# A change to a kernel

A Trainium2 kernel in raw Bass. Each change is traced through the code before it is run; then its result is given, and at the end why.

## The inputs

From the reference program:

~~~python
kernel_name = 'mk_hybrid_d1_jaxref_r8_0af0e0'
~~~

The reference program's inputs, by name, type and shape:

~~~text
L0_attn_a_x: float32 [2, 2048, 128]
L0_attn_a_w_a: float32 [128, 128]
L0_attn_a_w_x: float32 [128, 128]
L0_attn_a_w_out: float32 [128, 64]
L0_attn_a_mat_v_real: float32 [64, 64]
L0_attn_a_mat_v_imag: float32 [64, 64]
L0_attn_a_last_hidden_real: float32 [64]
L0_attn_a_last_hidden_imag: float32 [64]
L0_attn_b_W_qkv: float32 [384, 128]
L0_attn_b_W_out: float32 [128, 128]
L0_ffn_norm_weight: float32 [128]
L0_ffn_router_weight: float32 [16, 128]
L0_ffn_router_bias: float32 [16]
L0_ffn_fc1_weight: float32 [16, 512, 128]
L0_ffn_fc1_bias: float32 [16, 512]
L0_ffn_fc2_weight: float32 [16, 128, 512]
L0_ffn_fc2_bias: float32 [16, 128]
~~~

## The kernel

This version passes the check below. Parts that the changes do not touch are left out, as marked.

~~~python
from contextlib import ExitStack
import concourse.bass as bass
from concourse import mybir
F32 = mybir.dt.float32
BF16 = mybir.dt.bfloat16
F16 = mybir.dt.float16
I32 = mybir.dt.int32
U32 = mybir.dt.uint32
ALU = mybir.AluOpType
ACT = mybir.ActivationFunctionType
AX = mybir.AxisListType
P = 128
EPS = 1e-5
class Count:
    def __init__(self, engine, sem):
        self.engine, self.sem, self.n = engine, sem, 0
    def did(self, instruction):
        instruction.then_inc(self.sem, 1)
        self.n += 1
    def settle(self):
        self.engine.wait_ge(self.sem, self.n)
    def step(self, instruction):
        self.did(instruction)
        self.settle()
def build(nc, x, wa, wx, wo, vr, vi, vrT, viT, h0r, h0i, wqkvT, woutT, nw, rwT, rb, f1T, f1b, f2T, f2b, out):
    NB, LT, D = x.shape
    INNER = vr.shape[0]
    NTOK = NB * LT
    NT = NTOK // P
    TPG = 4
    NG = NT // TPG
    GW = TPG * P
    NK = LT // GW
    LEVELS = LT.bit_length() - 1
    NE = rwT.shape[1]
    NF = f1T.shape[2]
    FT = NF // P
    CAP = NTOK // NE
# ... lines 39 to 44 left out
    with ExitStack() as ctx:
        def sb(name, shape, dt=F32):
            return ctx.enter_context(nc.sbuf_tensor(name, shape, dt))
        def sem(name):
            return ctx.enter_context(nc.semaphore(name))
        ps = ctx.enter_context(nc.psum_tensor("ps", [P, 8, GW], F32))
        xs = sb("xs", [P, NT, D])
        xT = sb("xT", [P, NTOK])
        tb = sb("tb", [P, NT, TW])
        tbf = tb[:, :, :].rearrange("p a b -> p (a b)")
        ident = sb("ident", [P, P])
        ones = sb("ones", [P, P])
# ... lines 57 to 59 left out
        stage = sb("stage", [P, 2 * TPG, D])
# ... lines 61 to 71 left out
        def carve(n):
            off[0] += n
            return arena[:, off[0] - n:off[0]]
# ... lines 75 to 77 left out
        XC = carve(2 * (LT + 1)).rearrange("p (c t) -> p c t", c=2)
# ... lines 79 to 83 left out
        MB = tbf[:, 3600:3600 + 3 * 2 * D].rearrange("p (i b d) -> p i b d", i=3, b=NB)
# ... lines 85 to 93 left out
        before = sb("before", [P, P], F16)
# ... lines 95 to 101 left out
        tk = sb("tk", [P, 16])
# ... lines 103 to 105 left out
        zero = tbf[:, 3000:3000 + TPG * AW]
        off[0] = 0
        L = carve(GW)
        cnt = carve(GW)
        csg = carve(GW)
        exs = carve(GW)
        lesum = carve(2 * NE)
        rinv = carve(NT)
        smx = carve(NT)
        gt, eq = (carve(GW // 2).bitcast(F16) for _ in range(2))
        cs16, cd16 = (carve(GW // 2).bitcast(F16) for _ in range(2))
        acc1 = arena[:, off[0]:off[0] + NT * AW].rearrange("p (t w) -> p t w", w=AW)
        G16 = carve(NE * CAP // 2).bitcast(F16).rearrange("p (e s) -> p e s", e=NE)
        RX = 4
        XE = carve(RX * 2 * TW).rearrange("p (r h w) -> p r h w", r=RX, h=2)
        xeT = carve(2 * CAP).rearrange("p (r s) -> p r s", r=2)
        hT = carve(2 * FT * CAP).rearrange("p (r f s) -> p r f s", r=2, f=FT)
        yv = carve(2 * 2 * AW).rearrange("p (r h w) -> p r h w", r=2, h=2)
# ... lines 124 to 152 stand in the diff
        zeroed, tab_stored, cnt_stored, seg_in = sem("zeroed"), sem("tab_stored"), sem("cnt_stored"), sem("seg_in")
        xe_in = [sem(f"xe_in{r}") for r in range(RX)]
        scattered = [sem(f"scattered{i}") for i in range(2)]
        acc_in = [sem(f"acc_in{g}") for g in range(NG)]
        logit_prod, logit_T, logit_ready, exp_in, exped, tab_ready = (sem(n) for n in ("logit_prod", "logit_T", "logit_ready", "exp_in", "exped", "tab_ready"))
        counted, totalled = sem("counted"), sem("totalled")
        cand_ready, cnt_ready, seg16, seg_diff, onehot, slots_ready, idx_ready = (
            sem(n) for n in ("cand_ready", "cnt_ready", "seg16", "seg_diff", "onehot", "slots_ready", "idx_ready"))
        xe_T, xeT_ready, h_prod, h_ready, y_prod, y_ready, x_ready = (
            sem(n) for n in ("xe_T", "xeT_ready", "h_prod", "h_ready", "y_prod", "y_ready", "x_ready"))
        NR = 32
        BITS = 10
        NCOUNT = NR + 2
        x_in = [sem(f"x_in{g}") for g in range(NG)]
        wab_in, inv_in, wo_in, h0_in = sem("wab_in"), sem("inv_in"), sem("wo_in"), sem("h0_in")
        w_in = sem("w_in")
        stored = sem("stored")
        consts = sem("consts")
        dstep, pstep, gstep = sem("dstep"), sem("pstep"), sem("gstep")
        vp_ready, root_ready = sem("vp_ready"), sem("root_ready")
        normed, transposed, xT_ready = sem("normed"), sem("transposed"), sem("xT_ready")
        nw_sq, nw_norm, nw_Y, nw_Z, nw_X, nw_new = (sem(s) for s in ("nw_sq", "nw_norm", "nw_Y", "nw_Z", "nw_X", "nw_new"))
        bd_ready, mt_prod, mt_ready = sem("bd_ready"), sem("mt_prod"), sem("mt_ready")
        projected, squared, mag_ready, rooted, proj_used = (sem(s) for s in ("projected", "squared", "mag_ready", "rooted", "proj_used"))
        u_ready, u_used, s_ready = sem("u_ready"), sem("u_used"), sem("s_ready")
        lev_ready, raw_ready = sem("lev_ready"), sem("raw_ready")
        ao_ready, x1_ready = sem("ao_ready"), sem("x1_ready")
# ... lines 180 to 185 left out
        def _(sp):
            for t, src in ((RT[0:64, 0:64], vrT), (RT[64:128, 64:128], vrT), (RT[0:64, 64:128], viT), (RT[64:128, 0:64], viT),
                           (Rm[0:64, 0:64], vr), (Rm[64:128, 64:128], vr), (Rm[0:64, 64:128], vi), (Rm[64:128, 0:64], vi)):
                sp.dma_start(t, src).then_inc(inv_in, 16)
# ... lines 190 to 200 left out
            sp.wait_ge(consts, 2)
# ... lines 202 to 207 left out
            sp.dma_start(wqkv[:, :, :], wqkvT.rearrange("d (i n) -> d i n", i=3)).then_inc(wb_in, 16)
            sp.dma_start(wou[:, :], woutT).then_inc(wb_in, 16)
            sp.wait_ge(consts, 2)
# ... lines 211 to 221 left out
            def feed(f):
                sp.wait_ge(x1_ready if f == 0 else x3_ready, NG)
# ... lines 224 to 243 left out
            for g in range(NG):
                b, k = divmod(g, NK)
                sp.wait_ge(x_ready, NG + g + 1)
                sp.dma_start(out[b, k * GW:(k + 1) * GW, :].rearrange("(t p) d -> p t d", p=P),
                             xs[:, g * TPG:(g + 1) * TPG, :]).then_inc(stored, 16)
            sp.wait_ge(stored, 16 * NG)
        @block.gpsimd
        def _(pool):
            G = Count(pool, gstep)
# ... lines 253 to 255 left out
            for t, fill in ((ident[:, :], 1.0),):
                pool.affine_select(out=t, in_=t, compare_op=ALU.not_equal, fill=fill, base=0,
                                   pattern=[[-1, P]], channel_multiplier=1).then_inc(consts, 1)
            pool.memset(zero, 0.0)
            pool.memset(MB, 0.0)
            pool.memset(rwp[:, :, :], 0.0).then_inc(consts, 1)
            pool.wait_ge(consts, 2)
            G.did(pool.memset(same[:, :], 0.0))
            G.did(pool.memset(ione[:, 0:31], 1))
            G.did(pool.memset(ione[:, 31:32], 0))
            G.did(pool.memset(ish[:, 31:32], 0))
            G.did(pool.iota(ish[:, 0:31].bitcast(I32), [[-1, 31]], base=30, channel_multiplier=0))
            G.did(pool.iota(srow[:, :], [[1, CAP]], base=0, channel_multiplier=0, allow_small_or_imprecise_dtypes=True))
            G.step(pool.iota(scol[:, :], [[P, 2]], base=0, channel_multiplier=1, allow_small_or_imprecise_dtypes=True))
            for d in range(-(NCH - 1), NCH):
                G.step(pool.affine_select(out=same[:, :], in_=same[:, :], compare_op=ALU.not_equal, fill=1.0, base=-NE * d,
                                          pattern=[[-1, P]], channel_multiplier=1))
            G.did(pool.affine_select(out=before[:, :], in_=same[:, :], compare_op=ALU.is_gt, fill=0.0, base=0,
                                     pattern=[[1, P]], channel_multiplier=-1))
# ... lines 275 to 287 stand in the diff
            A = av
            for lv in range(1, LEVELS):
                n = LT >> lv
                B = lev[:, :, lo:lo + n]
                lo += n
                t1 = xT[:, 0:2 * n].rearrange("p (c t) -> p c t", c=2)
                t2 = xT[:, 2 * n:4 * n].rearrange("p (c t) -> p c t", c=2)
                even, odd = A[:, :, 0::2], A[:, :, 1::2]
                G.did(pool.tensor_tensor(t1, odd[:, 0:1, :].to_broadcast([P, 2, n]), even, ALU.mult))
                G.step(pool.tensor_tensor(t2, odd[:, 1:2, :].to_broadcast([P, 2, n]), even, ALU.mult))
                pool.tensor_tensor(B[:, 0, :], t1[:, 0, :], t2[:, 1, :], ALU.subtract).then_inc(lev_ready, 1)
                pool.tensor_tensor(B[:, 1, :], t1[:, 1, :], t2[:, 0, :], ALU.add).then_inc(lev_ready, 1)
                pool.wait_ge(lev_ready, 2 * lv)
                A = B
            def feed(f):
                pool.wait_ge(tab_stored, 16 * 4 * (f + 1))
                pool.wait_ge(zeroed, 16 * NG * 4)
# ... lines 305 to 316 left out
                for e in range(NE):
                    if e + RX - 1 < NE:
                        gather(e + RX - 1)
                    pool.wait_ge(y_ready, f * NE + e + 1)
                    if f * NE + e >= 2:
                        pool.wait_ge(scattered[e % 2], 32 * ((f * NE + e) // 2))
                    for h in range(2):
                        i = h * NE + e
                        pool.indirect_dma_start(out=acc[f][e % 2], out_offset=bass.IndirectOffsetOnAxis(ap=idx[:, i:i + 1], axis=0),
# ... lines 326 to 333 stand in the diff
            act.wait_ge(inv_in, 16 * 8)
            nc.scalar.activation(Zm[:, :], Rm[:, :], ACT.Square, accum_out=nrm[:, 0:1]).then_inc(nw_sq, 1)
            def root(run):
                act.wait_ge(vp_ready, run + 1)
                nc.scalar.activation(s_rt, s_vp, ACT.Sqrt).then_inc(root_ready, 1)
            def keep_xT(run, n, g):
                act.wait_ge(transposed, run * NG + n + 1)
                nc.scalar.activation(xT[:, g * GW:(g + 1) * GW], ps[:, 6 + n % 2, :], ACT.Copy).then_inc(xT_ready, 1)
            root(0)
            def squares(k):
# ... lines 344 to 346 left out
                for q in range(4):
                    last = nc.scalar.activation(sq[:, q, :], ps[:, q, :], ACT.Square)
                last.then_inc(squared, 1)
                nc.scalar.activation(av[:, :, k * GW:(k + 1) * GW], ps[:, 0:2, :], ACT.Copy)
                nc.scalar.activation(XC[:, :, 1 + k * GW:1 + (k + 1) * GW], ps[:, 2:4, :], ACT.Copy).then_inc(raw_ready, 1)
# ... lines 352 to 361 left out
            def feed(f):
# ... lines 363 to 365 left out
                for n in range(NG):
                    act.wait_ge(transposed, run * NG + n + 1)
                    nc.scalar.activation(xT[:, n * GW:(n + 1) * GW], ps[:, 6 + n % 2, :], ACT.Copy, scale=nwc[:, 0:1]
                                         ).then_inc(xT_ready, 1)
                act.wait_ge(exp_in, f + 1)
                nc.scalar.activation(exs, exs, ACT.Exp).then_inc(exped, 1)
                for e in range(NE):
                    n = f * NE + e
                    act.wait_ge(h_prod, n + 1)
                    if n >= 2:
                        act.wait_ge(y_prod, n - 1)
                    for t in range(FT):
                        last = nc.scalar.activation(hT[:, e % 2, t, :],
                                                    ps[:, 2 * (e % 2) + t // 2, (t % 2) * CAP:(t % 2 + 1) * CAP],
                                                    ACT.Gelu, bias=b1[:, e, t:t + 1])
# ... lines 381 to 413 stand in the diff
            pe.wait_ge(consts, 1)
            def transposes(run, n, tiles):
                pe.wait_ge(normed, run * NG + n + 1)
                if run * NG + n >= 2:
                    pe.wait_ge(xT_ready, run * NG + n - 1)
                for t in range(TPG):
                    last = nc.tensor.transpose(ps[:, 6 + n % 2, t * P:(t + 1) * P], tiles(t), ident[:, :])
                last.then_inc(transposed, 1)
            pe.wait_ge(nw_sq, 1)
            nc.tensor.matmul(ps[:, 5, 0:1], ones[:, :], nrm[:, 0:1], start=True, stop=True).then_inc(nw_norm, 1)
            done = [0]
            def inverse(upto):
                while done[0] < min(upto, HALVES):
                    i, half = divmod(done[0], 2)
                    if half == 0:
# ... lines 429 to 435 left out
            for k in range(NK):
# ... lines 437 to 441 left out
                for b in range(NB):
                    pe.wait_ge(xT_ready, 2 * k + b + 1)
                if k >= 1:
                    pe.wait_ge(raw_ready, k)
                for q in range(4):
                    if q == 2:
                        inverse(AT_NORM + 4 + AT_STEP * k)
                    for b in range(NB):
                        last = nc.tensor.matmul(ps[64 * b:64 * b + 64, q, :], waT[:, q, :],
                                                xT[:, (b * NK + k) * GW:(b * NK + k + 1) * GW], start=True, stop=True)
                last.then_inc(projected, 1)
            inverse(HALVES)
            pe.wait_ge(wo_in, 16 * (2 + 4))
            pe.wait_ge(xT_ready, NG)
# ... lines 456 to 461 left out
            for k in range(NK):
                bank = 4 + 2 * (k % 2)
# ... lines 464 to 470 left out
                nc.tensor.matmul(ps[:, bank + 1, :], BD[:, 0, :], xi, start=False, stop=True).then_inc(u_ready, 1)
            for n in range(2 * NK):
                pe.wait_ge(s_ready, 1 if n < NK else 2)
                if n >= 4:
                    pe.wait_ge(x1_ready, n - 3)
                for t in range(2):
                    at = (2 * n + t) * P
                    for i, lhs in enumerate((SS[:, 0, at:at + P], SS[:, 1, at:at + P], XC[:, 0, at + 1:at + 1 + P])):
                        last = nc.tensor.matmul(ps[:, n % 4, t * 2 * D:(t + 1) * 2 * D], lhs,
                                                MB[:, i, :, :].rearrange("p b d -> p (b d)"), start=(i == 0), stop=(i == 2))
                last.then_inc(ao_ready, 1)
            def feed(f):
# ... lines 483 to 486 left out
                pe.wait_ge(xT_ready, run * NG + NG)
                for i in range(2):
                    for c in range(4):
                        g = 2 * c + i
                        last = nc.tensor.matmul(ps[32 * c:32 * c + 32, 0, :], rwp[:, i, :], xT[:, g * GW:(g + 1) * GW],
                                                start=(i == 0), stop=(i == 1), skip_group_check=True)
                last.then_inc(logit_prod, 1)
                pe.wait_ge(logit_ready, f + 1)
                for q in range(TPG):
                    last = nc.tensor.transpose(ps[:, 1, q * P:(q + 1) * P], L[:, q * P:(q + 1) * P], ident[:, :])
                last.then_inc(logit_T, 1)
# ... lines 498 to 513 left out
                for h in range(2):
                    for e in range(NE):
                        last = nc.tensor.matmul(ps[:, 4 + h, e * 32:e * 32 + 32], G16[:, e, h * P:(h + 1) * P],
                                                cd16[:, e * 32:e * 32 + 32], start=True, stop=True)
                last.then_inc(slots_ready, 1)
                pe.wait_ge(idx_ready, f + 1)
                def turn(e):
# ... lines 521 to 524 left out
                    for h in range(2):
                        last = nc.tensor.transpose(ps[:, 4 + e % 2, h * P:(h + 1) * P],
                                                   XE[:, e % RX, h, 0:D], ident[:, :])
                    last.then_inc(xe_T, 1)
                turn(0)
                for e in range(NE + 1):
# ... lines 531 to 533 left out
                    if e < NE:
# ... lines 535 to 539 left out
                        for t in range(FT):
                            last = nc.tensor.matmul(ps[:, 2 * (e % 2) + t // 2, (t % 2) * CAP:(t % 2 + 1) * CAP],
                                                    f1w[:, e, t * P:(t + 1) * P], xeT[:, e % 2, :], start=True, stop=True)
                        last.then_inc(h_prod, 1)
                    if e >= 1:
                        m = e - 1
                        pe.wait_ge(h_ready, n)
                        if n - 1 >= 2:
                            pe.wait_ge(y_ready, n - 2)
                        for h in range(2):
                            for t in range(FT):
                                last = nc.tensor.matmul(ps[:, 6 + m % 2, h * P:(h + 1) * P], hT[:, m % 2, t, h * P:(h + 1) * P],
# ... lines 552 to 644 stand in the diff
            V = Count(dve, dstep)
            def tt(o, a, b, op):
                return nc.vector.tensor_tensor(o, a, b, op)
            def ts(o, a, s1, s2, op0, op1=None, **kw):
                if op1 is None:
                    return nc.vector.tensor_scalar(o, a, s1, s2, op0, **kw)
                return nc.vector.tensor_scalar(o, a, s1, s2, op0, op1, **kw)
            def stt(o, a, s, b, op0, op1, **kw):
                return nc.vector.scalar_tensor_tensor(o, a, s, b, op0, op1, **kw)
            def stats(g):
                for t in range(TPG):
                    V.did(nc.vector.bn_stats(bst[:, g * TPG + t, :], xs[:, g * TPG + t, :]))
            def scales(run, mul, eps, between=lambda: None):
                V.settle()
                V.did(tt(s_d, bst[:, :, 1], bst[:, :, 4], ALU.subtract))
                V.did(tt(s_w, bst[:, :, 2], bst[:, :, 5], ALU.add))
                V.step(tt(s_mean, bst[:, :, 1], bst[:, :, 4], ALU.add))
# ... lines 662 to 664 left out
                nc.vector.tensor_scalar(s_vp, s_w, mul / P, eps, ALU.mult, ALU.add).then_inc(vp_ready, 1)
# ... lines 666 to 672 left out
            def normalise(run, n, g, dst):
                for t in range(TPG):
                    j = g * TPG + t
                    last = nc.vector.tensor_scalar(dst(t), xs[:, j, :], s_mean[:, j:j + 1], s_r[:, j:j + 1],
                                                   ALU.subtract, ALU.mult)
                last.then_inc(normed, 1)
            dve.wait_ge(inv_in, 16 * 8)
            dve.wait_ge(nw_sq, 1)
            dve.wait_ge(consts, 1)
# ... lines 682 to 692 left out
            def inverse(n=1):
                for _ in range(n):
                    if done[0] == HALVES:
                        return
                    i, half = divmod(done[0], 2)
                    if half == 0:
                        dve.wait_ge(nw_Y, i + 1)
                        stt(Zm[:, :], ps[:, 5, 0:P], -1.0, aI[:, 0 if i < N_WIDE else 1, :], ALU.mult, ALU.add).then_inc(nw_Z, 1)
# ... lines 701 to 720 left out
            def coefficients(k):
# ... lines 722 to 725 left out
                nc.vector.tensor_tensor(mag, sq[:, 0:4:2, :], sq[:, 1:4:2, :], ALU.add).then_inc(mag_ready, 1)
# ... lines 727 to 733 left out
                X = XC[:, :, 1 + k * GW:1 + (k + 1) * GW]
# ... lines 735 to 738 left out
                tt(A, A, rec.rearrange("p (a t) -> p a t", a=1).to_broadcast([P, 2, GW]), ALU.mult).then_inc(proj_used, 1)
# ... lines 740 to 756 left out
            for b, r in enumerate((lo_, hi_)):
                V.did(nc.vector.tensor_copy(MB[r, 0, b, :], ps[r, 6, 0:D]))
                last = nc.vector.tensor_scalar(MB[r, 1, b, :], ps[r, 6, D:2 * D], -1.0, None, ALU.mult)
# ... lines 760 to 805 left out
            for n in range(2 * NK):
                dve.wait_ge(ao_ready, n + 1)
                row = xs[:, :, :].rearrange("p (b j) d -> p b j d", b=NB)[:, :, 2 * n:2 * n + 2, :]
# ... lines 809 to 812 left out
            def feed(f):
# ... lines 814 to 822 left out
                ex = exs.rearrange("p (t e) -> p t e", e=NE)
# ... lines 824 to 827 left out
                M, cand, neg, thr, lo, hi = (tku[:, i:i + 1] for i in range(6))
                basis, flip = tku[:, 10:11], tku[:, 11:12]
                junk = gt
                base = f * NCOUNT
# ... lines 832 to 835 left out
                dve.wait_ge(exped, f + 1)
# ... lines 837 to 841 left out
                dve.wait_ge(totalled, base + 1)
# ... lines 843 to 846 left out
                def bit(r, at):
                    ts(junk, L, cand.bitcast(F32), None, ALU.is_ge, ALU.add, accum_out=cn[:, 0:1]).then_inc(counted, 1)
                    tt(basis, M, nb[:, bass.ds(r, 1)], ALU.bitwise_or).then_inc(cand_ready, 1)
                    dve.wait_ge(totalled, at + (base + 2))
                    stt(flip, ps[:, 2, 0:1], CAP - 0.5, bits[:, bass.ds(r, 1)], ALU.is_ge, ALU.mult).then_inc(cand_ready, 1)
                    dve.wait_ge(cand_ready, at * 4 + (f * 4 * (NR - 1) + 2))
                    stt(cand, basis, flip, bits[:, bass.ds(r + 1, 1)], ALU.bitwise_xor, ALU.bitwise_or).then_inc(cand_ready, 1)
                    tt(M, basis, flip, ALU.bitwise_xor).then_inc(cand_ready, 1)
# ... lines 855 to 869 left out
                ts(eq, L, T, None, ALU.is_equal, ALU.add, accum_out=cn[:, 2:3]).then_inc(counted, 1)
                dve.wait_ge(counted, base + NR + 1)
                V.did(nc.vector.tensor_tensor_scan(cnt, eq, eq, 0.0, ALU.add, ALU.max))
                dve.wait_ge(totalled, base + NR + 1)
# ... lines 874 to 877 left out
                stt(gt, eq, 0.0, gt, ALU.add, ALU.add, accum_out=cn[:, 3:4]).then_inc(counted, 1)
                dve.wait_ge(counted, base + NR + 2)
                dve.wait_ge(totalled, base + NR + 2)
                V.step(nc.vector.tensor_copy(tk[:, 9:10], ps[:, 2, 3:4]))
                nc.vector.tensor_tensor_scan(cnt, gt, gt, tk[:, 9:10], ALU.add, ALU.max).then_inc(cnt_ready, 1)
# ... lines 883 to 898 left out
                ts(idx[:, :], lesum, 32.0 * P, None, ALU.add).then_inc(idx_ready, 1)
# ... lines 900 to 908 left out
                for e in range(NE):
# ... lines 910 to 916 left out
                    V.step(tt(y[:, :, 0:D], ps[:, 6 + e % 2, 0:2 * P].rearrange("p (h d) -> p h d", h=2),
                              b2[:, e:e + 1, :].to_broadcast([P, 2, D]), ALU.add))
                    for h in range(2):
                        V.did(ts(y[:, h, 0:D], y[:, h, 0:D], XE[:, e % RX, h, D + e:D + e + 1], None, ALU.mult))
                    nc.vector.tensor_copy(y[:, :, D:AW], XE[:, e % RX, :, D + e:D + e + 1]).then_inc(y_ready, 1)
                for g in range(NG):
                    t = slice(g * TPG, (g + 1) * TPG)
                    dve.wait_ge(acc_in[g], 32 * (f + 1))
                    V.step(tt(tb[:, t, 0:AW], tb[:, t, 0:AW], acc1[:, t, :], ALU.add))
                    gs = tb[:, t, D:AW].rearrange("p t a -> p (t a)")
                    V.step(stt(rinv[:, t], gs, 0.0, gs, ALU.is_equal, ALU.add))
                    V.step(nc.vector.reciprocal(rinv[:, t], rinv[:, t]))
                    for j in range(g * TPG, (g + 1) * TPG):
                        last = stt(xs[:, j, :], tb[:, j, 0:D], rinv[:, j:j + 1], xs[:, j, :], ALU.mult, ALU.add)
                    last.then_inc(x_ready, 1)
                    if f == 0:
                        dve.wait_ge(x_ready, g + 1)
# ... lines 934 to 1023 stand in the diff
    import concourse.bacc as bacc
    from concourse.bass_utils import run_bass_kernel_spmd as run
    i = {k[3:]: np.asarray(v) for k, v in inputs.items()}
    inner, dim = i["attn_a_w_out"].shape[1], i["attn_a_w_out"].shape[0]
    E, F, _ = i["ffn_fc1_weight"].shape
    p = 128
    arrays = {
        "x": i["attn_a_x"],
        "wa": i["attn_a_w_a"].reshape(inner, 2, dim).transpose(2, 1, 0),
        "wx": i["attn_a_w_x"].reshape(inner, 2, dim).transpose(2, 1, 0),
        "wo": i["attn_a_w_out"].T,
# ... lines 1035 to 1041 stand in the diff
        "f1b": i["ffn_fc1_bias"].reshape(E, F // p, p).transpose(2, 0, 1),
        "f2T": i["ffn_fc2_weight"].reshape(E, dim, F // p, p).transpose(3, 0, 2, 1),
        "f2b": i["ffn_fc2_bias"],
    }
    arrays = {k: np.ascontiguousarray(v) for k, v in arrays.items()}
    nc = bacc.Bacc("TRN2", target_bir_lowering=False, num_devices=1)
    args = {k: nc.dram_tensor(f"in_{k}", v.shape, mybir.dt.from_np(v.dtype), kind="ExternalInput").ap() for k, v in arrays.items()}
    args["out"] = nc.dram_tensor("out_0", arrays["x"].shape, F32, kind="ExternalOutput").ap()
# ... lines 1050 to 1052 left out
~~~

## The check

Each version is built for the chip and then run in the instruction-level simulator with its race detector on. The run must end, and the outputs must be finite and agree with the reference within bounds. A version can fail by a data race, a semaphore race, a deadlock, NaN or inf, wrong values, a read of memory that it has not written, or a refusal by the build. The simulator fills memory that was never written with NaN and refuses most reads of bytes that still belong to an earlier tile.

## Change 1, to the kernel above

~~~diff
--- before.py
+++ after.py
@@ -124,29 +124,25 @@
         b2 = carve(NE * D).rearrange("p (e d) -> p e d", e=NE)
         assert off[0] <= 18440
         HD = 8
+        NH = D // HD
         wqkv = sb("wqkv", [P, 3, P])
         wou = sb("wou", [P, D])
-        B8 = sb("B8", [P, P])
-        causal = sb("causal", [P, P])
-        rowm = sb("rowm", [P, 4])
-        zc = sb("zc", [P, 1])
+        sel = sb("sel", [P, 2, 32])
         off[0] = 0
-        qn, kT, kt, vn, rden, On = (carve(2 * GW).rearrange("p (r t) -> p r t", r=2) for _ in range(6))
-        vpad = carve(2 * TPG * 512).rearrange("p (r t n) -> p r t n", r=2, t=TPG)
-        att = carve(2 * 2048).rearrange("p (r o n) -> p r o n", r=2, o=4)
-        exq, exk, Zc, exz = carve(GW), carve(GW), carve(GW), carve(GW)
-        S = carve(2 * P).rearrange("p (r n) -> p r n", r=2)
-        Stmp = carve(P)
+        qn, kn, Zs, Zc, On = (carve(2 * GW).rearrange("p (r t) -> p r t", r=2) for _ in range(5))
+        KV = carve(2 * GW).rearrange("p (r t) -> p r t", r=2)
+        ST = carve(2 * HD * GW).rearrange("p (r i t) -> p r i t", r=2, i=HD)
+        exq, exk, one_row = carve(GW), carve(GW), carve(GW)
+        rd = carve(2 * TPG * NH).rearrange("p (r n) -> p r n", r=2)
         assert off[0] <= 18440
-        Q4 = tbf[:, 0:2 * 4 * GW].rearrange("p (r i t) -> p r i t", r=2, i=4)
+        QS = tbf[:, 0:HD * GW].rearrange("p (i t) -> p i t", i=HD)
+        V_ORDER = [2 * j + i for i in range(2) for j in range(HD // 2)]
         wb_in = sem("wb_in")
-        vpad_zero = sem("vpad_zero")
-        b8_ready = sem("b8_ready")
-        q_prod, q_min, q_exp, q_ready, q4_ready = (sem(n) for n in ("q_prod", "q_min", "q_exp", "q_ready", "q4_ready"))
-        k_prod, k_min, k_exp, k_ready = (sem(n) for n in ("k_prod", "k_min", "k_exp", "k_ready"))
-        v_prod, v_ready, kt_prod, kt_ready = (sem(n) for n in ("v_prod", "v_ready", "kt_prod", "kt_ready"))
-        qz_ready, den_prod, den_ready = (sem(n) for n in ("qz_ready", "den_prod", "den_ready"))
-        sc_prod, sc_masked, num_prod, num_used, s_upd = (sem(n) for n in ("sc_prod", "sc_masked", "num_prod", "num_used", "s_upd"))
+        q_prod, q_neg, q_exp, q_ready = (sem(n) for n in ("q_prod", "q_neg", "q_exp", "q_ready"))
+        k_prod, k_neg, k_exp, k_ready = (sem(n) for n in ("k_prod", "k_neg", "k_exp", "k_ready"))
+        v_prod, v_used, state_ready, z_ready = (sem(n) for n in ("v_prod", "v_used", "state_ready", "z_ready"))
+        qz_ready, qs_ready, den_prod, rden_ready = (sem(n) for n in ("qz_ready", "qs_ready", "den_prod", "rden_ready"))
+        rep_prod, num_prod, on_ready = (sem(n) for n in ("rep_prod", "num_prod", "on_ready"))
         fin_prod, x3_ready = sem("fin_prod"), sem("x3_ready")
         wf_in = [sem(f"wf_in{q}") for q in range(4)]
         router_in, b2_in, fb_in = sem("router_in"), sem("b2_in"), sem("fb_in")
@@ -275,13 +271,15 @@
             G.step(pool.tensor_copy(differ[:, :], ident[:, :]))
             pool.affine_select(out=differ[:, :], in_=differ[:, :], compare_op=ALU.not_equal, fill=-1.0, base=-1,
                                pattern=[[-1, P]], channel_multiplier=1).then_inc(consts, 1)
-            b8 = B8[:, :].rearrange("p (j e) -> p j e", e=HD)
-            G.step(pool.affine_select(out=causal[:, :], in_=ones[:, :], compare_op=ALU.is_ge, fill=0.0, base=0,
-                                      pattern=[[1, P]], channel_multiplier=-1))
-            G.step(pool.affine_select(out=b8, in_=ones[:, :].rearrange("p (j e) -> p j e", e=HD), compare_op=ALU.is_ge, fill=0.0,
-                                      base=0, pattern=[[-HD, P // HD], [0, HD]], channel_multiplier=1))
-            pool.affine_select(out=b8, in_=b8, compare_op=ALU.is_ge, fill=0.0, base=HD - 1,
-                               pattern=[[HD, P // HD], [0, HD]], channel_multiplier=-1).then_inc(consts, 1)
+            G.step(pool.memset(sel[:, :, :], 0.0))
+            for i in range(2):
+                half = sel[:, i, i * NH:(i + 1) * NH]
+                G.step(pool.affine_select(out=half, in_=ones[:, 0:NH], compare_op=ALU.is_ge, fill=0.0, base=0,
+                                          pattern=[[-HD, NH]], channel_multiplier=1))
+                G.did(pool.affine_select(out=half, in_=half, compare_op=ALU.is_ge, fill=0.0, base=HD - 1,
+                                         pattern=[[HD, NH]], channel_multiplier=-1))
+            G.settle()
+            pool.tensor_copy(tk[:, 12:14], ones[:, 0:2]).then_inc(consts, 1)
             pool.wait_ge(proj_used, NK)
             pool.wait_ge(projected, NK)
             lo = 0
@@ -326,8 +324,18 @@
                                                 in_=yv[:, e % 2, h, :], in_offset=None, compute_op=ALU.add
                                                 ).then_inc(scattered[e % 2], 16)
             feed(0)
-            pool.wait_ge(x_ready, NG)
-            pool.memset(vpad, 0.0).then_inc(vpad_zero, 1)
+            for n in range(NG):
+                r = n % 2
+                pool.wait_ge(z_ready, n + 1)
+                if n >= 2:
+                    pool.wait_ge(den_prod, n - 1)
+                pool.tensor_tensor(Zc[:, r, :], Zs[:, r, :], qn[:, r, :], ALU.mult).then_inc(qz_ready, 1)
+                for i in range(HD):
+                    u = n * HD + i
+                    pool.wait_ge(state_ready, u + 1)
+                    if n >= 1:
+                        pool.wait_ge(num_prod, 2 * (n - 1) + i // 4 + 1)
+                    pool.tensor_tensor(QS[:, i, :], ST[:, r, i, :], qn[:, r, :], ALU.mult).then_inc(qs_ready, 1)
             feed(1)
         @block.scalar
         def _(act):
@@ -381,33 +389,18 @@
                     last.then_inc(h_ready, 1)
             feed(0)
             root(2)
-            act.wait_ge(vpad_zero, 1)
-            act.wait_ge(b8_ready, 1)
+            def exp_min(prod, bank, ex, ready, neg, exped, n):
+                act.wait_ge(prod, n + 1)
+                if n >= 1:
+                    act.wait_ge(ready, n)
+                nc.scalar.activation(ex, ps[:, bank, :], ACT.Relu, scale=-1.0).then_inc(neg, 1)
+                act.wait_ge(neg, n + 1)
+                nc.scalar.activation(ex, ex, ACT.Exp, scale=-1.0).then_inc(exped, 1)
             for n in range(NG):
-                r = n % 2
                 act.wait_ge(transposed, 2 * NG + n + 1)
-                nc.scalar.activation(xT[:, n * GW:(n + 1) * GW], ps[:, 6, :], ACT.Copy).then_inc(xT_ready, 1)
-                act.wait_ge(q_min, n + 1)
-                nc.scalar.activation(exq, exq, ACT.Exp).then_inc(q_exp, 1)
-                act.wait_ge(k_min, n + 1)
-                nc.scalar.activation(exk, exk, ACT.Exp).then_inc(k_exp, 1)
-                act.wait_ge(v_prod, n + 1)
-                if n >= 2:
-                    act.wait_ge(num_prod, TPG * (n - 1))
-                nc.scalar.activation(vn[:, r, :], ps[:, 7, :], ACT.Copy)
-                src = ps[:, 7, :].rearrange("p (a i e) -> p a i e", i=4, e=HD)
-                dst = vpad[:, r, :, :].rearrange("p t (o i n) -> p (t o) i n", o=4, i=4)
-                for i in range(4):
-                    last = nc.scalar.activation(dst[:, :, i, HD * i:HD * i + HD], src[:, :, i, :], ACT.Copy)
-                last.then_inc(v_ready, 1)
-                act.wait_ge(q_ready, n + 1)
-                if n >= 2:
-                    act.wait_ge(sc_prod, 4 * TPG * (n - 1))
-                for i in range(4):
-                    last = nc.scalar.activation(Q4[:, r, i, :], qn[:, r, :], ACT.Copy, scale=rowm[:, i:i + 1])
-                last.then_inc(q4_ready, 1)
-                act.wait_ge(kt_prod, n + 1)
-                nc.scalar.activation(kt[:, r, :], ps[:, 6, :], ACT.Copy).then_inc(kt_ready, 1)
+                nc.scalar.activation(xT[:, n * GW:(n + 1) * GW], ps[:, 5, :], ACT.Copy).then_inc(xT_ready, 1)
+                exp_min(q_prod, 6, exq, q_ready, q_neg, q_exp, n)
+                exp_min(k_prod, 5, exk, k_ready, k_neg, k_exp, n)
             feed(1)
         @block.tensor
         def _(pe):
@@ -552,93 +545,85 @@
                                                         f2w[:, m, t, :], start=(t == 0), stop=(t == FT - 1))
                         last.then_inc(y_prod, 1)
             feed(0)
-            def use(i, n):
-                r, cols = n % 2, slice(n * GW, (n + 1) * GW)
-                if i == 0:
-                    pe.wait_ge(normed, 2 * NG + n + 1)
-                    if n == 0:
-                        pe.wait_ge(x_ready, NG)
-                    else:
-                        pe.wait_ge(kt_ready, n)
-                    for t in range(TPG):
-                        last = nc.tensor.transpose(ps[:, 6, t * P:(t + 1) * P], stage[:, r * TPG + t, :], ident[:, :])
-                    last.then_inc(transposed, 1)
-                if i == 1:
-                    pe.wait_ge(wb_in, 32)
-                    pe.wait_ge(xT_ready, 2 * NG + n + 1)
-                    if n >= 2:
-                        pe.wait_ge(x3_ready, n - 1)
-                    elif n == 1:
-                        pe.wait_ge(den_ready, 1)
-                    nc.tensor.matmul(ps[:, 7, :], wqkv[:, 0, :], xT[:, cols], start=True, stop=True).then_inc(q_prod, 1)
-                if i == 2:
-                    nc.tensor.matmul(ps[:, 6, :], wqkv[:, 1, :], xT[:, cols], start=True, stop=True).then_inc(k_prod, 1)
-                if i == 3:
-                    pe.wait_ge(q_ready, n + 1)
-                    for t in range(TPG):
-                        c0 = n * GW + t * P
-                        last = nc.tensor.matmul(ps[:, 7, t * P:(t + 1) * P], xT[:, c0:c0 + P], wqkv[:, 2, :], start=True, stop=True)
-                    last.then_inc(v_prod, 1)
-                if i == 4:
-                    pe.wait_ge(k_ready, n + 1)
-                    for t in range(TPG):
-                        last = nc.tensor.transpose(ps[:, 6, t * P:(t + 1) * P], kT[:, r, t * P:(t + 1) * P], ident[:, :])
-                    last.then_inc(kt_prod, 1)
-                if i == 5:
-                    pe.wait_ge(qz_ready, n + 1)
-                    pe.wait_ge(v_ready, n + 1)
-                    nc.tensor.matmul(ps[:, 7, :], B8[:, :], Zc, start=True, stop=True).then_inc(den_prod, 1)
-            def scores(T):
-                n, t = divmod(T, TPG)
-                r = n % 2
-                pe.wait_ge(q4_ready, n + 1)
-                for o in range(4):
-                    if T >= 1:
-                        pe.wait_ge(sc_masked, 4 * (T - 1) + o + 1)
-                    q = slice(32 * o, 32 * o + 32)
-                    nc.tensor.matmul(ps[:, o, :], kT[q, r, t * P:(t + 1) * P], Q4[q, r, :, t * P:(t + 1) * P],
-                                     start=True, stop=True, tile_position=(32 * o, 0)).then_inc(sc_prod, 1)
-            def numerator(T):
-                n, t = divmod(T, TPG)
-                r, bank, first = n % 2, 4 + T % 2, T % (NT // NB) == 0
-                cols = slice(t * P, (t + 1) * P)
-                pe.wait_ge(kt_ready, n + 1)
-                pe.wait_ge(v_ready, n + 1)
-                pe.wait_ge(sc_masked, 4 * (T + 1))
-                if T >= 2:
-                    pe.wait_ge(num_used, T - 1)
-                if not first:
-                    pe.wait_ge(s_upd, T)
-                    nc.tensor.matmul(ps[:, bank, 0:P], S[:, T % 2, :], qn[:, r, cols], start=True, stop=False, skip_group_check=True)
-                for i in range(4):
-                    for o in range(4):
-                        nc.tensor.matmul(ps[32 * o:32 * o + 32, bank, 0:P], vpad[:, r, t, (4 * o + i) * 32:(4 * o + i + 1) * 32],
-                                         att[:, T % 2, o, i * P:(i + 1) * P], start=(first and i == 0), stop=(i == 3),
-                                         skip_group_check=True)
-                nc.tensor.matmul(ps[:, bank, P:2 * P], kt[:, r, cols], vn[:, r, cols], start=True, stop=True,
-                                 skip_group_check=True).then_inc(num_prod, 1)
+            def to_xT(m):
+                pe.wait_ge(normed, 2 * NG + m + 1)
+                pe.wait_ge(x_ready, NG)
+                if m >= 1:
+                    pe.wait_ge(k_ready, m)
+                if m >= 2:
+                    pe.wait_ge(rden_ready, m - 1)
+                for t in range(TPG):
+                    last = nc.tensor.transpose(ps[:, 5, t * P:(t + 1) * P], stage[:, (m % 2) * TPG + t, :], ident[:, :])
+                last.then_inc(transposed, 1)
+            def project_q(m):
+                pe.wait_ge(xT_ready, 2 * NG + m + 1)
+                if m >= 1:
+                    pe.wait_ge(q_ready, m)
+                if m >= 3:
+                    pe.wait_ge(x3_ready, m - 2)
+                nc.tensor.matmul(ps[:, 6, :], wqkv[:, 0, :], xT[:, m * GW:(m + 1) * GW], start=True, stop=True).then_inc(q_prod, 1)
+            def project_k(m):
+                nc.tensor.matmul(ps[:, 5, :], wqkv[:, 1, :], xT[:, m * GW:(m + 1) * GW], start=True, stop=True).then_inc(k_prod, 1)
+            def spread_v(n, i):
+                u = n * HD + i
+                if u >= 4:
+                    pe.wait_ge(v_used, u - 3)
+                pe.wait_ge(xT_ready, 2 * NG + n + 1)
+                w = wqkv[:, 2, V_ORDER[i]::HD].rearrange("p (h a) -> p h a", a=1).to_broadcast([P, NH, HD])
+                nc.tensor.matmul(ps[:, u % 4, :], w, xT[:, n * GW:(n + 1) * GW], start=True, stop=True).then_inc(v_prod, 1)
+            def numerator(n, i):
+                pe.wait_ge(qs_ready, n * HD + 4 * i + 4)
+                if i == 0 and n >= 1:
+                    pe.wait_ge(on_ready, n)
+                for j in range(4):
+                    last = nc.tensor.matmul(ps[32 * j:32 * j + 32, 4, :], sel[:, i, :], QS[:, 4 * i + j, :],
+                                            start=(i == 0), stop=(i == 1), skip_group_check=True)
+                last.then_inc(num_prod, 1)
+            def denominator(n):
+                pe.wait_ge(qz_ready, n + 1)
+                if n + 1 < NG:
+                    pe.wait_ge(k_ready, n + 2)
+                for t in range(TPG):
+                    last = nc.tensor.matmul(ps[:, 5, t * NH:(t + 1) * NH], Zc[:, n % 2, t * P:(t + 1) * P], sel[:, 0, 0:NH],
+                                            start=True, stop=True)
+                last.then_inc(den_prod, 1)
+            def spread_reciprocals(n):
+                pe.wait_ge(rden_ready, n + 1)
+                if n >= 1:
+                    pe.wait_ge(on_ready, n)
+                for t in range(TPG):
+                    r16 = rd[:, n % 2, t * NH:(t + 1) * NH].rearrange("p (a h) -> p a h", a=1).to_broadcast([P, HD, NH])
+                    last = nc.tensor.matmul(ps[:, 7, t * P:(t + 1) * P], r16, ident[:, :], start=True, stop=True)
+                last.then_inc(rep_prod, 1)
+            def project_out(n):
+                pe.wait_ge(on_ready, n + 1)
+                if n + 2 < NG:
+                    pe.wait_ge(q_ready, n + 3)
+                for t in range(TPG):
+                    last = nc.tensor.matmul(ps[:, 6, t * P:(t + 1) * P], On[:, n % 2, t * P:(t + 1) * P], wou[:, :],
+                                            start=True, stop=True)
+                last.then_inc(fin_prod, 1)
             pe.wait_ge(consts, 4)
-            for i in range(6):
-                use(i, 0)
-            scores(0)
-            for T in range(NT):
-                n, t = divmod(T, TPG)
-                if T + 1 < NT and t < 3:
-                    scores(T + 1)
-                if n + 1 < NG and t < 3:
-                    use(2 * t, n + 1)
-                    use(2 * t + 1, n + 1)
-                if T + 1 < NT and t == 3:
-                    scores(T + 1)
-                numerator(T)
-                if t == 3:
-                    pe.wait_ge(num_used, T + 1)
-                    if n + 1 < NG:
-                        pe.wait_ge(den_ready, n + 2)
-                    for j in range(TPG):
-                        last = nc.tensor.matmul(ps[:, 7, j * P:(j + 1) * P], On[:, n % 2, j * P:(j + 1) * P], wou[:, :],
-                                                start=True, stop=True)
-                    last.then_inc(fin_prod, 1)
+            pe.wait_ge(wb_in, 32)
+            to_xT(0)
+            project_q(0)
+            project_k(0)
+            for n in range(NG + 1):
+                for i in range(HD):
+                    if n < NG:
+                        spread_v(n, i)
+                    if n + 1 < NG and i in (1, 2, 3):
+                        (to_xT, project_q, project_k)[i - 1](n + 1)
+                    if n >= 1 and i == 3:
+                        numerator(n - 1, 1)
+                    if n >= 1 and i == 4:
+                        spread_reciprocals(n - 1)
+                    if n < NG and i == 5:
+                        denominator(n)
+                    if n >= 1 and i == 6:
+                        project_out(n - 1)
+                    if n < NG and i == 7:
+                        numerator(n, 0)
             feed(1)
         @block.vector
         def _(dve):
@@ -934,90 +919,83 @@
                         stats(g)
             feed(0)
             scales(2, 1.0, EPS)
-            nc.vector.tensor_reduce(rowm[:, :], B8[:, :].rearrange("p (o i e) -> p i e o", o=4, i=4)[:, :, 0, :], AX.X, ALU.add
-                                    ).then_inc(b8_ready, 1)
+            V.step(nc.vector.memset(one_row, 1.0))
             def norm_b(n):
                 if n >= 2:
                     dve.wait_ge(transposed, 2 * NG + n - 1)
                 normalise(2, n, n, lambda t: stage[:, (n % 2) * TPG + t, :])
             def take_q(n):
-                dve.wait_ge(q_prod, n + 1)
-                ts(exq, ps[:, 7, :], 0.0, None, ALU.min).then_inc(q_min, 1)
+                dve.wait_ge(q_exp, n + 1)
                 if n >= 2:
-                    dve.wait_ge(num_prod, TPG * (n - 1))
-                    dve.wait_ge(q4_ready, n - 1)
-                dve.wait_ge(q_exp, n + 1)
-                V.step(stt(qn[:, n % 2, :], ps[:, 7, :], 0.0, exq, ALU.max, ALU.add))
-                ts(qn[:, n % 2, :], qn[:, n % 2, :], HD ** -0.5, None, ALU.mult).then_inc(q_ready, 1)
+                    dve.wait_ge(qs_ready, HD * (n - 1))
+                stt(qn[:, n % 2, :], ps[:, 6, :], 0.0, exq, ALU.max, ALU.add).then_inc(q_ready, 1)
             def take_k(n):
                 r = n % 2
-                dve.wait_ge(k_prod, n + 1)
-                ts(exk, ps[:, 6, :], 0.0, None, ALU.min).then_inc(k_min, 1)
+                dve.wait_ge(k_exp, n + 1)
+                stt(kn[:, r, :], ps[:, 5, :], 0.0, exk, ALU.max, ALU.add).then_inc(k_ready, 1)
+                dve.wait_ge(k_ready, n + 1)
                 if n % NK:
-                    V.step(nc.vector.tensor_copy(zc[:, :], exz[:, GW - 1:GW]))
-                dve.wait_ge(k_exp, n + 1)
-                stt(kT[:, r, :], ps[:, 6, :], 0.0, exk, ALU.max, ALU.add).then_inc(k_ready, 1)
-                dve.wait_ge(k_ready, n + 1)
-                V.step(nc.vector.tensor_tensor_scan(exz, kT[:, r, :], kT[:, r, :], zc[:, :] if n % NK else 0.0, ALU.add, ALU.max))
-                dve.wait_ge(q_ready, n + 1)
-                tt(Zc, exz, qn[:, r, :], ALU.mult).then_inc(qz_ready, 1)
+                    dve.wait_ge(z_ready, n)
+                nc.vector.tensor_tensor_scan(Zs[:, r, :], kn[:, r, :], kn[:, r, :], Zs[:, 1 - r, GW - 1:GW] if n % NK else 0.0,
+                                             ALU.add, ALU.max).then_inc(z_ready, 1)
+            def times_k(u):
+                dve.wait_ge(v_prod, u + 1)
+                tt(KV[:, u % 2, :], ps[:, u % 4, :], kn[:, u // HD % 2, :], ALU.mult).then_inc(v_used, 1)
+            def running_sum(u):
+                n, i = divmod(u, HD)
+                r = n % 2
+                dve.wait_ge(v_used, u + 1)
+                if n >= 2:
+                    dve.wait_ge(qs_ready, u - 2 * HD + 1)
+                if n % NK:
+                    dve.wait_ge(state_ready, u - HD + 1)
+                nc.vector.tensor_tensor_scan(ST[:, r, i, :], one_row, KV[:, u % 2, :], ST[:, 1 - r, i, GW - 1:GW] if n % NK else 0.0,
+                                             ALU.mult, ALU.add).then_inc(state_ready, 1)
             def take_den(n):
                 dve.wait_ge(den_prod, n + 1)
-                V.step(ts(rden[:, n % 2, :], ps[:, 7, :], 1e-6, None, ALU.max))
-                nc.vector.reciprocal(rden[:, n % 2, :], rden[:, n % 2, :]).then_inc(den_ready, 1)
-            def mask(T):
-                if T >= 2:
-                    dve.wait_ge(num_prod, T - 1)
-                for o in range(4):
-                    dve.wait_ge(sc_prod, 4 * T + o + 1)
-                    tt(att[:, T % 2, o, :].rearrange("p (i l) -> p i l", i=4), ps[:, o, :].rearrange("p (i l) -> p i l", i=4),
-                       causal[:, :].rearrange("p (i l) -> p i l", i=1).to_broadcast([P, 4, P]), ALU.mult).then_inc(sc_masked, 1)
-            def take_numerator(T):
-                n, t = divmod(T, TPG)
-                r, bank, cols = n % 2, 4 + T % 2, slice(t * P, (t + 1) * P)
-                dve.wait_ge(num_prod, T + 1)
-                first = T % (NT // NB) == 0
-                V.did(tt(S[:, (T + 1) % 2, :] if first else Stmp, ps[:, bank, P:2 * P], B8[:, :], ALU.mult))
-                dve.wait_ge(den_ready, n + 1)
-                tt(On[:, r, cols], ps[:, bank, 0:P], rden[:, r, cols], ALU.mult).then_inc(num_used, 1)
-                if first:
-                    nc.vector.tensor_copy(tk[:, 12:13], tk[:, 13:14]).then_inc(s_upd, 1)
-                else:
-                    V.settle()
-                    dve.wait_ge(s_upd, T)
-                    tt(S[:, (T + 1) % 2, :], S[:, T % 2, :], Stmp, ALU.add).then_inc(s_upd, 1)
+                if n >= 2:
+                    dve.wait_ge(rep_prod, n - 1)
+                V.step(ts(rd[:, n % 2, :], ps[:, 5, 0:TPG * NH], 1e-6 * HD ** 0.5, None, ALU.max))
+                nc.vector.reciprocal(rd[:, n % 2, :], rd[:, n % 2, :]).then_inc(rden_ready, 1)
+            def divide(n):
+                dve.wait_ge(num_prod, 2 * (n + 1))
+                dve.wait_ge(rep_prod, n + 1)
+                if n >= 2:
+                    dve.wait_ge(fin_prod, n - 1)
+                V.step(nc.vector.tensor_copy(On[:, n % 2, :], ps[:, 4, :]))
+                tt(On[:, n % 2, :], On[:, n % 2, :], ps[:, 7, :], ALU.mult).then_inc(on_ready, 1)
             def add_out(n):
                 dve.wait_ge(fin_prod, n + 1)
                 row = xs[:, n * TPG:(n + 1) * TPG, :].rearrange("p t d -> p (t d)")
-                tt(row, row, ps[:, 7, :], ALU.add).then_inc(x3_ready, 1)
+                tt(row, row, ps[:, 6, :], ALU.add).then_inc(x3_ready, 1)
                 dve.wait_ge(x3_ready, n + 1)
                 stats(n)
-            V.did(nc.vector.memset(tk[:, 13:14], 0.0))
             norm_b(0)
             norm_b(1)
             take_q(0)
             take_k(0)
-            take_den(0)
-            mask(0)
-            for T in range(NT):
-                n, t = divmod(T, TPG)
-                if T + 1 < NT and t < 3:
-                    mask(T + 1)
-                if t == 0 and n >= 1:
-                    add_out(n - 1)
-                if n + 1 < NG:
-                    if t == 0:
+            times_k(0)
+            for n in range(NG + 1):
+                for i in range(HD):
+                    u = n * HD + i
+                    if i == HD - 1 and n + 1 < NG:
+                        dve.wait_ge(k_ready, n + 2)
+                    if u + 1 < NG * HD:
+                        times_k(u + 1)
+                    if n < NG:
+                        running_sum(u)
+                    if i == 0 and n + 2 < NG:
+                        norm_b(n + 2)
+                    if i == 3 and n + 1 < NG:
                         take_q(n + 1)
-                    if t == 1:
+                    if i == 4 and n + 1 < NG:
                         take_k(n + 1)
-                    if t == 2:
-                        take_den(n + 1)
-                        if n + 2 < NG:
-                            norm_b(n + 2)
-                if T + 1 < NT and t == 3:
-                    mask(T + 1)
-                take_numerator(T)
-            add_out(NG - 1)
+                    if i == 5 and n >= 1:
+                        divide(n - 1)
+                    if i == 6 and n < NG:
+                        take_den(n)
+                    if i == 7 and n >= 1:
+                        add_out(n - 1)
             feed(1)
 def kernel(**inputs):
     import numpy as np
@@ -1035,7 +1013,7 @@
         "vr": i["attn_a_mat_v_real"], "vi": i["attn_a_mat_v_imag"],
         "vrT": i["attn_a_mat_v_real"].T, "viT": i["attn_a_mat_v_imag"].T,
         "h0r": i["attn_a_last_hidden_real"].reshape(inner, 1), "h0i": i["attn_a_last_hidden_imag"].reshape(inner, 1),
-        "wqkvT": i["attn_b_W_qkv"].T, "woutT": i["attn_b_W_out"].T,
+        "wqkvT": i["attn_b_W_qkv"].T, "woutT": i["attn_b_W_out"].T.reshape(dim // 8, 8, dim).transpose(1, 0, 2).reshape(dim, dim),
         "nw": i["ffn_norm_weight"].reshape(dim, 1),
         "rwT": i["ffn_router_weight"].T, "rb": i["ffn_router_bias"].reshape(E, 1),
         "f1T": i["ffn_fc1_weight"].transpose(2, 0, 1),
~~~

### Trace

1. The diff, in order.
 - Allocations: `B8`, `causal`, `rowm`, `zc` go. `sel` [P,2,32] arrives. The arena is recarved as qn, kn, Zs, Zc, On, KV, ST, exq, exk, one_row, rd. `QS` takes tbf 0:4096. The semaphores are renamed.
 - Pool setup: `sel` is built, and the fourth `consts` increment moves to a copy into `tk[:, 12:14]`.
 - Pool attention: writes `Zc`, `QS`; waits z_ready, den_prod, state_ready, num_prod.
 - ACT: `exp_min` on banks 6 and 5, xT copy from bank 5.
 - PE: banks 0-3 v, 4 numerator, 5 xT/k/denominator, 6 q/output, 7 reciprocals.
 - DVE: prefix scans, products, division.
 - Host: rows of `woutT` are permuted.

2. Sizes. The router's `g = 2 * c + i` with c<4 gives NG=8, so NT=32, NTOK=4096; NB=2 gives LT=2048, NK=4; two 128-slot halves give CAP=256, NE=16; D=128, NH=16. Arena: six buffers of 1024 make 6144, ST 8192 makes 14336, three rows of 512 make 15872, rd 128 makes 16000, under 18440. The removed layout used 16768, so no new arena bytes are reached. QS is 4096 columns, exactly Q4's old range. SBUF outside the arena shrinks.

3. `sel`. memset is stepped. For i=0, columns 0:16 keep 1 where p-8j>=0 (stepped), then where 8j+7-p>=0. Result: 1 iff p//8==j. i=1 does the same in columns 16:32. `G.settle()` precedes the copy carrying `consts`; printed increments are ident, rwp, differ, this one: 4. PE has `pe.wait_ge(consts, 4)`. All 64 columns are written before that. Printed tk uses stop at column 11, apart from the removed dummy columns 12 and 13.

4. Algebra. exp(-relu(-x)) is exp(min(x,0)), and adding max(x,0) gives the old feature. The dropped factor 8^-0.5 on q scales numerator and denominator alike, and the floor became `1e-6 * HD ** 0.5`, which matches. `spread_v` gives output partition 8h+a the v channel 8h+V_ORDER[i]; V_ORDER=[0,2,4,6,1,3,5,7]. Numerator matmul (i,j) uses QS[4i+j], component 2j+i, and writes partition 32j+16i+h = 16(2j+i)+h. The host reshape (16,8,128) transposed to (8,16,128) puts row 8h+c at 16c+h. `r16` repeats 16 heads 8 times, column 16a+h. All three layouts agree.

5. Scans. Zs: (kn+state) max kn, and kn is positive, so it is the running sum. ST: (1*state)+KV. At n=0 and n=4 the initial value is 0.0, the batch boundary. At n=1 the initial reads ST[:,0,i,511], guarded by `state_ready, u - HD + 1`; Zs by `z_ready, n`. `one_row` is set under V.step before any use.

6. PSUM accumulation. In bank 4, numerator(n,0) starts each of four separate quadrants, and numerator(n,1) adds to the same quadrants. No other matmul targets bank 4 between them. The zero half of `sel` makes each contribute nothing to the other's rows. Bank 5 denominator columns are four disjoint one-shot groups, so clearing bits costs nothing.

7. Bank 5 order: to_xT(0), k(0), to_xT(1), k(1), den(0), to_xT(2). to_xT(2) waits k_ready 2 and rden_ready 1, so DVE's den(0) read is over. project_k has no own wait; project_q before it waited xT_ready for the same m, which is ACT's read of bank 5. den(0) waits k_ready 2, after both the ACT and DVE reads of k(1), because DVE waited `k_exp`.

8. Bank 6 order: q(0), q(1), q(2), out(0), q(3). out(0) waits q_ready 3. q(3) waits x3_ready 1. Can out(6) overwrite out(5) before add_out(5), there being no q(8)? out(6) waits on_ready 7, from divide(6) in DVE iteration 7; add_out(5) ran in iteration 6 with its own `x3_ready` wait. Ordered. out(7) waits on_ready 8, after add_out(6).

9. Banks 0-3: spread u waits v_used u-3, the read by times_k(u-4). Banks 4 and 7: numerator(n,0) and spread_reciprocals(n) wait on_ready n, the division reading both for n-1. divide(n) waits num_prod 2n+2 and rep_prod n+1.

10. SBUF reuse. qn at n>=2: qs_ready 8(n-1) covers every Pool product of n-2, and the Zc product before them. Zs at n>=2 has no qz_ready wait; take_q(n) comes first on DVE and its qs_ready wait follows the Zc product on Pool's queue, whose completion needs each core past it. ST[r,i]: qs_ready u-15 covers the product of u-16. QS[0:4] at n waits num_prod 2n-1, QS[4:8] waits 2n: the numerators of n-1. Zc waits den_prod n-1, On waits fin_prod n-1, rd waits rep_prod n-1. Stage waits transposed of n-2.

11. Does Pool read qn before it is written? It waits z_ready n+1. On DVE, qn's write precedes the kn write, whose k_ready is waited before the scan; the Vector queue is strict FIFO. The printed normalise, with one increment on the last of four, leans on the same completion order. KV[u%2] is rewritten by a later DVE instruction than its reader, a write after read on one in-order engine; its previous write was waited through v_used.

12. Deadlock, iteration 0. PE den(0) needs k_ready 2, from DVE i=4, which needs times_k(5), hence spread(0,5), issued just before den(0). numerator(0,0) needs state 4, produced by DVE i=3. DVE i=7 times_k(8) needs spread(1,0), after numerator(0,0): met. Iteration 1: numerator(0,1) needs qs 8, state 8, after times_k(8): met. den(1) needs k_ready 3, DVE i=4, behind take_q(2) at i=3, which needs qs 8: met. divide(0) follows times_k(14), but spread(1,6) precedes project_out(0), and rep(0) came at i=4. numerator(1,0) needs qs 12; Pool's QS(1,0..3) need num_prod 1.

13. Middle and end. Iteration 2: take_q(3) needs qs 16, whose last four need num_prod 2: met. to_xT(3) needs rden 2, from iteration 1 i=6. Iteration 7: times_k stops at 63. Iteration 8: numerator(7,1), reciprocals, divide(7), out(7), add_out(7) follow in order. ACT's exp_min waits q_ready n and k_ready n, both from earlier trips.

14. Phase edges. Removing Pool's x_ready wait: its first write follows z_ready 1, on DVE after feed(0)'s tb reads and the settle in scales. PE waits `x_ready, NG` before bank 5, and all spreads follow. Feed(1)'s SP waits x3_ready 8, after add_out(7), which follows every matmul and Pool product. normed, transposed and xT_ready each still gain 8.

15. Operand rules. Pool touches no PSUM. Each DVE instruction has at most one PSUM tensor. Output rows 32j with 32 columns are legal column tiles. The stationary operands with step 0 keep dim 0 as partitions; the Trainium skill does not say whether a repeated stationary step is refused, and no printed line shows one. This is the residual build risk.

16. Weighing: no fault emerged in values, order or progress. The riskiest access is Pool's read of qn and Zs under z_ready, closed by `dve.wait_ge(k_ready, n + 1)` before the scan and by DVE's order. The bank 6 tail is closed by on_ready. A pass is the forecast, with the broadcast stationary operand as the remaining doubt.

Verdict before the run: it passes the check (chance of passing: 87 in 100).

### Result

The version was refused by the build.

~~~text
AssertionError: matmul: the stationary operand (lhsT) lowers to [[384, 128], [8, 16], [0, 8]], which must be a [K, M] pattern with exactly one free dimension (got 3 dims including the partition dim); slice or rearrange lhsT so its free dims merge (the compiler back end: "RHS AP can only have one free dimension")
  line 1028, in kernel: build(nc, **args)
  line 405, in build: @block.tensor
  line 614, in _: spread_v(n, i)
  line 573, in spread_v: nc.tensor.matmul(ps[:, u % 4, :], w, xT[:, n * GW:(n + 1) * GW], start=True, stop=True).then_inc(v_prod, 1)
~~~

## Trying a fix

The build refuses the stationary operand of `spread_v`. Its pattern `[[384, 128], [8, 16], [0, 8]]` is 128 partitions of `wqkv` rows (3 * 128 = 384), then 16 heads at step 8, then step 0 repeated 8 times by `to_broadcast([P, NH, HD])`. Steps 8 and 0 cannot merge, so two free dimensions remain where exactly one is allowed. The change's line `w = wqkv[:, 2, V_ORDER[i]::HD]...` set it off. Step 15 named repeated stationary steps only as an open risk. `r16` in `spread_reciprocals` has the same slip: step 0 eight times, then sixteen elements at step 1. A repair can store both repetitions in SBUF and hand PE contiguous 128-column slices. Vector instructions accept the broadcast as an input, so DVE writes the eight weight blocks once and the reciprocals in repeated form; the layouts stay unchanged.

~~~diff
--- before.py
+++ after.py
@@ -135,4 +135,6 @@
         exq, exk, one_row = carve(GW), carve(GW), carve(GW)
         rd = carve(2 * TPG * NH).rearrange("p (r n) -> p r n", r=2)
+        v_rep = carve(HD * P).rearrange("p (i n) -> p i n", i=HD)
+        r_rep = carve(2 * GW).rearrange("p (r n) -> p r n", r=2)
         assert off[0] <= 18440
         QS = tbf[:, 0:HD * GW].rearrange("p (i t) -> p i t", i=HD)
@@ -144,4 +146,5 @@
         qz_ready, qs_ready, den_prod, rden_ready = (sem(n) for n in ("qz_ready", "qs_ready", "den_prod", "rden_ready"))
         rep_prod, num_prod, on_ready = (sem(n) for n in ("rep_prod", "num_prod", "on_ready"))
+        v_rep_ready = sem("v_rep_ready")
         fin_prod, x3_ready = sem("fin_prod"), sem("x3_ready")
         wf_in = [sem(f"wf_in{q}") for q in range(4)]
@@ -570,6 +573,6 @@
                     pe.wait_ge(v_used, u - 3)
                 pe.wait_ge(xT_ready, 2 * NG + n + 1)
-                w = wqkv[:, 2, V_ORDER[i]::HD].rearrange("p (h a) -> p h a", a=1).to_broadcast([P, NH, HD])
-                nc.tensor.matmul(ps[:, u % 4, :], w, xT[:, n * GW:(n + 1) * GW], start=True, stop=True).then_inc(v_prod, 1)
+                nc.tensor.matmul(ps[:, u % 4, :], v_rep[:, i, :], xT[:, n * GW:(n + 1) * GW],
+                                 start=True, stop=True).then_inc(v_prod, 1)
             def numerator(n, i):
                 pe.wait_ge(qs_ready, n * HD + 4 * i + 4)
@@ -593,6 +596,6 @@
                     pe.wait_ge(on_ready, n)
                 for t in range(TPG):
-                    r16 = rd[:, n % 2, t * NH:(t + 1) * NH].rearrange("p (a h) -> p a h", a=1).to_broadcast([P, HD, NH])
-                    last = nc.tensor.matmul(ps[:, 7, t * P:(t + 1) * P], r16, ident[:, :], start=True, stop=True)
+                    last = nc.tensor.matmul(ps[:, 7, t * P:(t + 1) * P], r_rep[:, n % 2, t * P:(t + 1) * P], ident[:, :],
+                                            start=True, stop=True)
                 last.then_inc(rep_prod, 1)
             def project_out(n):
@@ -606,4 +609,5 @@
             pe.wait_ge(consts, 4)
             pe.wait_ge(wb_in, 32)
+            pe.wait_ge(v_rep_ready, 1)
             to_xT(0)
             project_q(0)
@@ -921,4 +925,10 @@
             scales(2, 1.0, EPS)
             V.step(nc.vector.memset(one_row, 1.0))
+            dve.wait_ge(wb_in, 32)
+            for i in range(HD):
+                last = nc.vector.tensor_copy(v_rep[:, i, :].rearrange("p (h a) -> p h a", a=HD),
+                                             wqkv[:, 2, V_ORDER[i]::HD].rearrange("p (h a) -> p h a", a=1
+                                                                                 ).to_broadcast([P, NH, HD]))
+            last.then_inc(v_rep_ready, 1)
             def norm_b(n):
                 if n >= 2:
@@ -957,5 +967,9 @@
                     dve.wait_ge(rep_prod, n - 1)
                 V.step(ts(rd[:, n % 2, :], ps[:, 5, 0:TPG * NH], 1e-6 * HD ** 0.5, None, ALU.max))
-                nc.vector.reciprocal(rd[:, n % 2, :], rd[:, n % 2, :]).then_inc(rden_ready, 1)
+                for t in range(TPG):
+                    last = nc.vector.reciprocal(r_rep[:, n % 2, t * P:(t + 1) * P].rearrange("p (a h) -> p a h", a=HD),
+                                                rd[:, n % 2, t * NH:(t + 1) * NH].rearrange("p (a h) -> p a h", a=1
+                                                                                            ).to_broadcast([P, HD, NH]))
+                last.then_inc(rden_ready, 1)
             def divide(n):
                 dve.wait_ge(num_prod, 2 * (n + 1))
~~~

Both PE operands become contiguous rows of 128. The carve grows from 16000 to 18048, within 18440. `v_rep_ready` orders the one-time copies before PE, and DVE needs nothing from PE for them. `rden_ready` keeps its count, and the existing `rep_prod` wait now protects `r_rep`. The remaining risks are a left-out user of arena columns above 16768 and a race or wrong value that the refusal hid; neither appears in the printed lines, so a pass is likely. Chance of passing: 82 in 100.

The patched version failed with a data race.

~~~text
RaceCondition: Single-core race (core 0)
WRITE(arena) without proper synchronization with prior op READ(arena) which is DVE instruction #793, but this WRITE is only synchronized with DVE instructions through #791.
Prior Instruction I-4497 : DVE TensorScalarPtr wait:S[v_used]>=1 out=[dt.float32@arena_set+6144:[[18440, 128], [1, 512]]] in=[dt.float32@arena_set+15360:[[18440, 128], [1, 512]], 0, dt.float32@arena_set+5120:[[18440, 128], [1, 512]]] op0=AluOpType.mult reverse0=False op1=AluOpType.add reverse1=False apply_transpose=False is_tensor_scalar_addr=False is_scalar_tensor_tensor=True is_tensor_tensor_scan=True negate_second_output=False  update:S[state_ready]++1
[cut]
~~~

### A second try, on top of the first

The refusal is gone; the first patch held, and a race that the refusal hid now shows. The message is cut before it names the writer. Its prior read is a scan that waits `v_used` 1, writes `ST[:, 0, 0, :]` at 6144 and reads `one_row` at 15360 and `KV[:, 0, :]` at 5120: `running_sum(0)`, DVE #793. The only printed next write over those inputs is `times_k(2)` into `KV[:, 0, :]`. DVE has then waited only for `v_used` 1, which is `times_k(0)`, #791; #792 is `times_k(1)`. Step 11 trusted queue order for this write after read, and the checker does not. The fault line is the unguarded product in `times_k`. Before rewriting a slot, `times_k(u)` must wait until `running_sum(u - 2)` has finished, which is `state_ready` at `u - 1`.

~~~diff
--- before.py
+++ after.py
@@ -951,4 +951,6 @@
             def times_k(u):
                 dve.wait_ge(v_prod, u + 1)
+                if u >= 2:
+                    dve.wait_ge(state_ready, u - 1)
                 tt(KV[:, u % 2, :], ps[:, u % 4, :], kn[:, u // HD % 2, :], ALU.mult).then_inc(v_used, 1)
             def running_sum(u):
~~~

`running_sum(u - 2)` always stands ahead of `times_k(u)` on DVE, so the wait can be met and adds no deadlock. It closes every reuse of both `KV` slots. Other DVE reuses have waits behind them: `kn` through `v_used`, `Zs` through `k_ready` and `den_prod`, `ST` through `state_ready` and `qs_ready`, `rd` through `rep_prod`, `On` through `fin_prod`. What stays open is a later race or a wrong value that this one hid, since the run stopped early in the phase. Chance of passing: 80 in 100.

The patched version passed the check.

The pass confirms that both stored repetitions build and that the wait on `state_ready` removes the race; the two hunks for `r_rep` and `v_rep` were not tested apart, and the patched version was not run on a chip. The patch cures both faults for the check. The second message is cut before it names the writer; that it is `times_k(2)` is inferred from the printed order, and the pass bears it out. DVE takes its instructions in order, and the checker's report alone does not show that a chip would give wrong values without this wait, so the wait may do no more than satisfy the check. The first try says "neither appears in the printed lines"; the race did, in `times_k` and `running_sum`.

## Why change 1 failed

Two rules decide. From the first message: a stationary operand has one free dimension, and two that each count more than one element merge only if the outer step equals the inner step times the inner count; 8 is not 0 * 8, and in `r16` 0 is not 1 * 16. The removed version passed plain slices such as `wqkv[:, 0, :]` and `B8[:, :]`. From the second: the checker wants a Vector write ordered after an earlier Vector read of the same bytes by a waited count or an explicit drain, even though both are on one engine. The two `KV` slots are new, so no older wait covered them.

On a chip. The build refuses this version, so no program exists and nothing reaches a chip.

The trace in hindsight. Step 15 reached the right operand but asked only whether "a repeated stationary step is refused", and left that as "residual build risk" beneath a pass at 87. It never lowered the pattern to steps and counts; the number of free dimensions was the question, not the zero step alone. The printed code gave a hint: stationary operands that passed, such as `SS[:, 0, at:at + P]`, `f1w[:, e, t * P:(t + 1) * P]` and `rwp[:, i, :]`, each have one free dimension, while the old `Q4[q, r, :, ...]`, with two, was a moving operand. Step 4 checked the head order of both broadcasts, not whether they were legal.

Step 11 found the second place too, the rewrite of `KV[u%2]`, and accepted it as "a write after read on one in-order engine". The question for the check was which DVE count had been waited for: `v_used` covered the slot's previous write, not the scan that read it. Step 16's "no fault emerged in values, order or progress" is therefore false as to order under this check.

To carry over. When a change gives matmul a strided or broadcast lhsT, write its lowered [step, count] pairs and check that all free dimensions merge into one; a head slice such as `::HD` followed by `to_broadcast` does not. For each reused slot, also find the wait that covers its last reader, even on the same engine.
